# A change to a kernel

A Trainium2 kernel in raw Bass. Each change is traced through the code before it is run; then its result is given, and at the end why.

## The inputs

The reference program's inputs, by name, type and shape:

~~~text
x: float32 [4, 256, 256]
cond_1024: float32 [4, 128]
L0_cond_W3: float32 [128, 256]
L0_cond_b3: float32 [256]
L0_cond_W2: float32 [256, 256]
L0_cond_b2: float32 [256]
L0_ffn_ln_w: float32 [256]
L0_ffn_ff_ln_w: float32 [256]
L0_ffn_wq: float32 [256, 2048]
L0_ffn_wk: float32 [256, 512]
L0_ffn_wv: float32 [256, 512]
L0_ffn_wo: float32 [2048, 256]
L0_ffn_wg: float32 [256, 16]
L0_ffn_w1: float32 [16, 256, 256]
L0_ffn_w3: float32 [16, 256, 256]
L0_ffn_w2: float32 [16, 256, 256]
~~~

## The kernel

This version passes the check below. Parts that the changes do not touch are left out, as marked.

~~~python
from contextlib import ExitStack
import numpy as np
import concourse.bass as bass
from concourse import mybir
from concourse.alu_op_type import AluOpType as ALU
F32 = mybir.dt.float32
F32R = mybir.dt.float32r
BF16 = mybir.dt.bfloat16
ACT = mybir.ActivationFunctionType
X = mybir.AxisListType.X
P = 128
B, S, D = 4, 256, 256
NT = B * S // P
KD = D // P
HEADS, KV, HD = 32, 8, 64
GH = HEADS // KV
E, TOPK = 16, 4
EPS = 1e-5
QKV = GH * HD + 2 * HD
ROT = (GH + 1) * HD
WQ, WO = KD * QKV, 2 * D
EW = 3 * KD * D
BIG = 3.0e38
SMALL = dict(cond=0, b3=4, ln=6, ffln=8, wg=10, ident=42)
NSMALL = 170
def build(nc, small, w3, w2c, b2, xT, xn, rope, mask, attw, expw, out):
    with ExitStack() as outer:
        def sem(name):
            return outer.enter_context(nc.semaphore(name))
        def keep(name, shape, dt=F32):
            return outer.enter_context(nc.sbuf_tensor(name, shape, dt))
        sm = keep("sm", [P, NSMALL])
        ident = sm[:, SMALL["ident"]:SMALL["ident"] + P]
        ident_bf = keep("ident_bf", [P, P], BF16)
        mask_sb = keep("mask_sb", [P, P], BF16)
        ones = keep("ones", [P, P])
        y = keep("y", [P, NT, D])
        actT_hi = keep("actT_hi", [P, KD, B * S], F32R)
        actT_lo = keep("actT_lo", [P, KD, B * S], F32R)
        ss = keep("ss", [P, 2, NT])
        var = keep("var", [P, 2, NT])
# ... lines 42 to 50 left out
        psum = outer.enter_context(nc.psum_tensor("psum", [P, 8, 512], F32))
        def tmp(name, shape, dt=F32):
            return keep(name, shape, dt)
        att_raw = tmp("att_raw", [P, WQ + WO])
        att_hi = tmp("att_hi", [P, 2, WQ + WO], F32R)
        att_lo = tmp("att_lo", [P, 2, WQ + WO], F32R)
        rope_sb = tmp("rope_sb", [P, 2, 2, ROT])
        rc = tmp("rc", [P, 2, ROT])
        rs_ = tmp("rs_", [P, 2, ROT])
        rot = tmp("rot", [P, 2, ROT + HD])
        qT_hi = tmp("qT_hi", [P, 2, S], F32R)
        qT_lo = tmp("qT_lo", [P, 2, S], F32R)
        kT_hi = tmp("kT_hi", [P, S], F32R)
        kT_lo = tmp("kT_lo", [P, S], F32R)
        v_hi = tmp("v_hi", [P, B, 2, 2, HD], F32R)
        v_lo = tmp("v_lo", [P, B, 2, 2, HD], F32R)
        prob = tmp("prob", [P, 2, 2, 3 * P])
        pT_hi = tmp("pT_hi", [P, 2, 2, 3 * P], F32R)
# ... lines 69 to 83 left out
        with ExitStack() as early:
            def etmp(name, shape, dt=F32):
                return early.enter_context(nc.sbuf_tensor(name, shape, dt))
# ... lines 87 to 101 left out
        with ExitStack() as late:
            def etmp(name, shape, dt=F32):
                return late.enter_context(nc.sbuf_tensor(name, shape, dt))
# ... lines 105 to 111 left out
        w2_in = sem("w2_in")
# ... lines 113 to 120 left out
        ones_set = sem("ones_set")
        qemb_ps = sem("qemb_ps")
        pre_dve = sem("pre_dve")
        w2h_set = sem("w2h_set")
        w2_split = sem("w2_split")
# ... lines 126 to 138 left out
        attw_split = sem("attw_split")
        attwo_split = sem("attwo_split")
        atth_set = sem("atth_set")
        proj_ps = sem("proj_ps")
        rope_mul = sem("rope_mul")
        vh_set = sem("vh_set")
        vl_set = sem("vl_set")
# ... lines 146 to 180 left out
        PJ, QT, PV = 4, 6, 7
        S_BANK, PT_BANK = 0, 2
        NORM_BANK = (7, 3, 7, 3, 4, 6, 4, 6)
        LOGT_BANK, LOGIT_BANK = (7, 5), 4
        LAST = 4 * KV - 1
        def before(g, b):
            return (g, b - 1) if b else (g - 1, B - 1)
        def after(g, b):
            return (g, b + 1) if b < B - 1 else (g + 1, 0)
        def run_steps(eng, step):
            for b in range(B):
                step(0, b, b >= 1, b >= 2, True)
            with eng.Fori(1, KV - 1) as g:
                for b in range(B):
                    step(g, b, True, True, True)
            for b in range(B):
                step(KV - 1, b, True, True, b < B - 1)
        def wait(eng, s, count):
            if not isinstance(count, int) or count > 0:
                eng.wait_ge(s, count)
        @block.sync
        def _(sp):
# ... lines 203 to 205 left out
            for b in range(B):
                sp.dma_start(xTs[:, :, b * S:(b + 1) * S], xv[b]).then_inc(x_in[b], 16)
                if b == 0:
                    sp.dma_start(w2_raw[:, :, :], w2c.rearrange("(k p) n -> p k n", p=P)).then_inc(w2_in, 16)
                    sp.dma_start(b2_sb[:, 0:D], b2).then_inc(cond_in, 16)
                    sp.dma_start(b2_sb[:, D:], b2).then_inc(cond_in, 16)
            sp.dma_start(att_raw[:, :], attw[0]).then_inc(attw_in, 16)
            sp.dma_start(rope_sb[:, :, :, :], rope).then_inc(rope_in, 16)
            sp.dma_start(mask_sb[:, :], mask).then_inc(mask_in, 16)
            for e in range(2):
                sp.dma_start(exp_raw[:, e, :], expw[e]).then_inc(expw_in[e], 16)
            with sp.Fori(1, KV) as g:
                sp.wait_ge(attwo_split, g)
                sp.dma_start(att_raw[:, :], attw[g]).then_inc(attw_in, 16)
            sp.wait_ge(proj_ps, 8 * KV)
            sp.dma_start(x_sb[:, :, :], xn.rearrange("(t p) d -> p t d", p=P)).then_inc(xn_in, 16)
            with sp.Fori(1, E // 2) as ep:
                for par in range(2):
                    sp.wait_ge(expw_split, 2 * ep + par - 1)
                    sp.dma_start(exp_raw[:, par, :], expw[2 * ep + par]).then_inc(expw_in[par], 16)
            ov = out.rearrange("(t p) d -> p t d", p=P)
            for c in range(4):
                sp.wait_ge(acc_set, 4 * (E - 1) + c + 1)
                sp.dma_start(ov[:, 2 * c:2 * c + 2, :], y[:, 2 * c:2 * c + 2, :]).then_inc(stored, 16)
            sp.wait_ge(stored, 64)
        @block.tensor
        def _(pe):
            def three(out_ap, sh, sl, mh, ml, start, stop):
                pe.matmul(out_ap, sh, mh, start=start, stop=False)
                pe.matmul(out_ap, sh, ml, start=False, stop=False)
                return pe.matmul(out_ap, sl, mh, start=False, stop=stop)
            pe.wait_ge(small_in, 16)
            pe.wait_ge(cond_in, 48)
            for k in range(KD):
                mm = pe.matmul(psum[:, 4, k * B:(k + 1) * B], w3_sb[:, k * P:(k + 1) * P],
                               sm[:, 0:B], start=True, stop=True)
            mm.then_inc(qemb_ps, 1)
            pe.wait_ge(w2_split, 1)
            for b in range(B):
                for part in range(2):
                    pe.matmul(psum[:, b, :], ones_r[0:1, :], b2_parts[:, part, :], start=part == 0, stop=False)
            pe.wait_ge(w2_split, 2)
            for b in range(B):
                pe.wait_ge(xql_set, b + 1)
                for t in range(2):
                    tok = slice(b * S + t * P, b * S + (t + 1) * P)
                    for k in range(KD):
                        mm = three(psum[:, b, t * D:(t + 1) * D], actT_hi[:, k, tok], actT_lo[:, k, tok],
                                   w2_hi[:, k, :], w2_lo[:, k, :], False, t == 1 and k == KD - 1)
                mm.then_inc(cond_ps, 1)
            def norm_T(n):
                pe.wait_ge(hn_set, n + 1)
                if n % B >= 2:
                    pe.wait_ge(hl_set, n - 1)
                elif n == 1:
                    pe.wait_ge(y_set, B)
                for k in range(KD):
                    for t in range(2):
                        mm = pe.transpose(psum[:, NORM_BANK[n], k * S + t * P:k * S + (t + 1) * P],
                                          hn[:, n % 2, t, k * P:(k + 1) * P], ident)
                mm.then_inc(hnT_ps, 1)
            def proj(g, b, t):
                i = 4 * g + b
                if t == 0:
                    pe.wait_ge(attw_split, g + 1)
                    wait(pe, qkl_set, i)
                else:
                    wait(pe, x1_set, i - 3)
                if isinstance(g, int) and g == 0:
                    pe.wait_ge(hl_set, b + 1)
                tok = slice(b * S + t * P, b * S + (t + 1) * P)
                for k in range(KD):
                    w = slice(k * QKV, (k + 1) * QKV)
                    mm = three(psum[:, PJ + t, 0:QKV], hT_hi[:, k, tok], hT_lo[:, k, tok],
                               att_hi[:, g % 2, w], att_lo[:, g % 2, w], k == 0, k == KD - 1)
                mm.then_inc(proj_ps, 1)
            def qkT(g, b):
                i = 4 * g + b
                pe.wait_ge(rope_add, i + 1)
                pe.wait_ge(vl_set, 2 * i + 2)
                for p in range(2):
                    for t in range(2):
                        pe.transpose(psum[:, QT, p * S + t * P:p * S + (t + 1) * P],
                                     rot[:, t, p * P:(p + 1) * P], ident)
                for t in range(2):
                    mm = pe.transpose(psum[:, PJ, t * P:(t + 1) * P], rot[:, t, 2 * P:3 * P], ident)
                mm.then_inc(qkT_ps, 1)
            def scores(g, b, p):
                i = 4 * g + b
                m = 2 * i + p
                pe.wait_ge(qkl_set, i + 1)
                wait(pe, exp_set, m)
                if isinstance(g, int) and g == 0 and b == 0 and p == 0:
                    pe.wait_ge(mask_in, 16)
                    pe.wait_ge(consts_set, 1)
                for t in range(2):
                    keys, cols = slice(0, (t + 1) * P), slice(t * P, t * P + (t + 1) * P)
                    q = slice(t * P, (t + 1) * P)
                    for n, (qs, ks) in enumerate(((qT_hi, kT_hi), (qT_hi, kT_lo), (qT_lo, kT_hi))):
                        for h in range(2):
                            r = slice(h * HD, (h + 1) * HD)
                            pe.matmul(psum[:, S_BANK + h, cols], qs[r, p, q], ks[r, keys],
                                      start=n == 0, stop=False)
                    for h in range(2):
                        mm = pe.matmul(psum[:, S_BANK + h, 2 * t * P:(2 * t + 1) * P], ident_bf[:, :],
                                       mask_sb[:, :], start=False, stop=True)
                mm.then_inc(score_ps, 1)
            def probT(g, b, p):
                m = 2 * (4 * g + b) + p
                pe.wait_ge(norm_set, m + 1)
                wait(pe, pTl_set, m)
                if isinstance(g, int) and m == 0:
                    pe.wait_ge(hl_set, B)
                for h in range(2):
                    for blk in range(3):
                        mm = pe.transpose(psum[:, PT_BANK + h, blk * P:(blk + 1) * P],
                                          prob[:, p, h, blk * P:(blk + 1) * P], ident)
                mm.then_inc(pT_ps, 1)
            def value(g, b, p):
                m = 2 * (4 * g + b) + p
                pe.wait_ge(pTl_set, m + 1)
                wait(pe, ol_set, m)
                pv = psum[:, PV, :].rearrange("p (h s) -> p h s", h=2)
                for kt in range(2):
                    pt = slice(2 * kt * P, 2 * kt * P + S - kt * P)
                    mm = three(pv[:, :, kt * P:S],
                               v_hi[:, b, kt, :, :].rearrange("p a e -> p (a e)"),
                               v_lo[:, b, kt, :, :].rearrange("p a e -> p (a e)"),
                               pT_hi[:, p, :, pt], pT_lo[:, p, :, pt], kt == 0, kt == 1)
                mm.then_inc(pv_ps, 1)
            def output(g, b):
                i = 4 * g + b
                pe.wait_ge(ol_set, 2 * i + 2)
                pe.wait_ge(attwo_split, g + 1)
                wait(pe, x1_set, i)
                for t in range(2):
                    q = slice(t * P, (t + 1) * P)
                    for p in range(2):
                        w = slice(WQ + p * D, WQ + (p + 1) * D)
                        mm = three(psum[:, PJ + 1, t * D:(t + 1) * D], oT_hi[:, b % 2, p, q], oT_lo[:, b % 2, p, q],
                                   att_hi[:, g % 2, w], att_lo[:, g % 2, w], p == 0, p == 1)
                mm.then_inc(wo_ps, 1)
            norm_T(0)
            proj(0, 0, 0)
            proj(0, 0, 1)
            norm_T(1)
            qkT(0, 0)
            norm_T(2)
            norm_T(3)
            def step(g, b, has1, has2, more):
                nxt, prv = after(g, b), before(g, b)
                scores(g, b, 0)
                if more:
                    proj(*nxt, 0)
                    proj(*nxt, 1)
                if has1:
                    probT(*prv, 1)
                    value(*prv, 0)
                scores(g, b, 1)
                if more:
                    qkT(*nxt)
                if has1:
                    value(*prv, 1)
                probT(g, b, 0)
                if has2:
                    output(*before(*prv))
# ... lines 372 to 380 left out
            def router():
                pe.wait_ge(pre_pool, 3)
                pe.wait_ge(x1_set, 4 * KV)
                for hf in range(2):
                    tok = slice(hf * 512, (hf + 1) * 512)
                    for k in range(KD):
                        w = wg2[:, k, :, :].rearrange("p a e -> p (a e)")
                        pe.matmul(psum[0:2 * E, LOGT_BANK[hf], :], w, actT_hi[:, k, tok], start=k == 0, stop=False)
                        mm = pe.matmul(psum[0:2 * E, LOGT_BANK[hf], :], w, actT_lo[:, k, tok],
                                       start=False, stop=k == KD - 1)
                mm.then_inc(logit_ps, 1)
            def router_T():
                pe.wait_ge(logT_set, 1)
                for tile in range(NT):
                    mm = pe.transpose(psum[:, LOGIT_BANK, tile * 2 * E:(tile + 1) * 2 * E],
                                      logT[:, tile * P:(tile + 1) * P], sm[0:2 * E, SMALL["ident"]:SMALL["ident"] + 2 * E])
                mm.then_inc(logitT_ps, 1)
            def up(e, par, hf, q):
                u = 4 * e + 2 * hf + q
# ... lines 400 to 405 left out
                for w, s in ((0, up1_ps), (1, up3_ps)):
                    for k in range(KD):
                        c = slice((w * KD + k) * D + q * P, (w * KD + k) * D + (q + 1) * P)
                        mm = three(psum[:, 2 * q + w, :], exp_hi[:, par, c], exp_lo[:, par, c],
                                   actT_hi[:, k, tok], actT_lo[:, k, tok], k == 0, k == KD - 1)
                    mm.then_inc(s, 1)
            def down(e, par, hf):
                j = 2 * e + hf
# ... lines 414 to 416 left out
                for c in range(2):
                    wait(pe, acc_set, 2 * j - 3 + c)
                    for tt in range(2):
                        tok = slice((2 * c + tt) * P, (2 * c + tt + 1) * P)
                        for q in range(2):
                            w = slice((2 * KD + q) * D, (2 * KD + q + 1) * D)
                            mm = three(psum[:, 4 + 2 * hf + c, tt * D:(tt + 1) * D],
                                       aT_hi[:, hf, q, tok], aT_lo[:, hf, q, tok],
                                       exp_hi[:, par, w], exp_lo[:, par, w], q == 0, q == 1)
                    mm.then_inc(down_ps, 1)
            def halves(ep, first):
                for par in range(2):
# ... lines 429 to 451 left out
        def _(act):
            def colsum(b):
                act.wait_ge(x_in[b], 16)
                for k in range(KD):
                    tok = slice(b * S, (b + 1) * S)
                    ins = act.activation(hT_hi[:, k, tok], xTs[:, k, tok], ACT.Copy,
                                         accum_out=vsum[:, b, k:k + 1])
                ins.then_inc(xsum_set, 1)
            def cond_hi(b):
                tok = slice(b * S, (b + 1) * S)
                act.wait_ge(vq_set, b + 1)
                for k in range(KD):
                    ins = act.activation(actT_hi[:, k, tok], xTs[:, k, tok], ACT.Identity,
                                         scale=qs[:, k, b:b + 1], bias=vq[:, b, k:k + 1])
                ins.then_inc(xqh_set, 1)
            def squares(n):
                b = n % B
                for t in range(2):
                    ins = act.activation(junk[:, t, :], y[:, 2 * b + t, :], ACT.Square,
                                         accum_out=ss[:, n // B, 2 * b + t:2 * b + t + 1])
                ins.then_inc(sq_set, 1)
            def root(n):
                b = n % B
                c = (slice(None), n // B, slice(2 * b, 2 * b + 2))
                act.wait_ge(sq_set, n + 1)
                act.activation(rstd[c], ss[c], ACT.Sqrt, scale=1.0 / D, bias=eps[:, :]).then_inc(std_set, 1)
            def norm_hi(n):
                b = n % B
                tok = slice(b * S, (b + 1) * S)
                dst = hT_hi if n < B else actT_hi
                w = SMALL["ln"] if n < B else SMALL["ffln"]
                act.wait_ge(hnT_ps, n + 1)
                for k in range(KD):
                    ins = act.activation(dst[:, k, tok], psum[:, NORM_BANK[n], k * S:(k + 1) * S], ACT.Copy,
                                         scale=sm[:, w + k:w + k + 1])
                ins.then_inc(hh_set, 1)
            def cond_out(b):
                act.wait_ge(cond_ps, b + 1)
                act.activation(y[:, 2 * b:2 * b + 2, :], psum[:, b, :].rearrange("p (t d) -> p t d", t=2),
                               ACT.Relu).then_inc(y_set, 1)
                act.wait_ge(y_set, b + 1)
            act.wait_ge(ones_set, 3)
            act.activation(root_eps[:, :], eps[:, :], ACT.Sqrt)
            colsum(0)
# ... lines 496 to 516 left out
            norm_hi(1)
            act.activation(ident_bf[:, :], ident, ACT.Copy).then_inc(consts_set, 1)
            def exps(g, b, p):
                m = 2 * (4 * g + b) + p
                act.wait_ge(max_set, m + 1)
                wait(act, pT_ps, m - 1)
                for t in range(2):
                    c = slice(t * P, t * P + (t + 1) * P)
                    for h in range(2):
                        ins = act.activation(prob[:, p, h, c], psum[:, S_BANK + h, c], ACT.Exp,
                                             bias=nmax[:, p, t, h:h + 1], accum_out=rsum[:, p, t, h:h + 1])
                ins.then_inc(exp_set, 1)
            def probT_hi(g, b, p):
                m = 2 * (4 * g + b) + p
                act.wait_ge(pT_ps, m + 1)
                wait(act, pv_ps, m - 1)
                act.activation(pT_hi[:, p, :, :], psum[:, PT_BANK:PT_BANK + 2, 0:3 * P], ACT.Copy)\
                   .then_inc(pTh_set, 1)
            def value_hi(g, b, p):
                i = 4 * g + b
                act.wait_ge(pv_ps, 2 * i + p + 1)
                wait(act, wo_ps, i - 1)
                for h in range(2):
                    r = slice(h * HD, (h + 1) * HD)
                    ins = act.activation(oT_hi[r, b % 2, p, :], psum[r, PV, h * S:(h + 1) * S], ACT.Copy)
                ins.then_inc(oh_set, 1)
            def qk_hi(g, b):
                i = 4 * g + b
                act.wait_ge(qkT_ps, i + 1)
                act.activation(qT_hi[:, :, :], psum[:, QT, :].rearrange("p (a s) -> p a s", a=2), ACT.Copy)
                act.activation(kT_hi[:, :], psum[:, PJ, 0:S], ACT.Copy).then_inc(qkh_set, 1)
            def residual_root(n):
                act.wait_ge(x1_set, 4 * (KV - 1) + n - B + 1)
                squares(n)
                root(n)
            qk_hi(0, 0)
            norm_hi(2)
            norm_hi(3)
            def step(g, b, has1, has2, more):
                prv = before(g, b)
                exps(g, b, 0)
                if has1:
                    probT_hi(*prv, 1)
                    value_hi(*prv, 0)
                if more:
                    qk_hi(*after(g, b))
                exps(g, b, 1)
                if not more:
                    residual_root(4)
                if has1:
                    value_hi(*prv, 1)
                probT_hi(g, b, 0)
            run_steps(act, step)
            probT_hi(KV - 1, B - 1, 1)
            value_hi(KV - 1, B - 1, 0)
            residual_root(5)
            value_hi(KV - 1, B - 1, 1)
            norm_hi(4)
            residual_root(6)
# ... lines 576 to 579 left out
            def unit(e, hf, q):
                u = 4 * e + 2 * hf + q
                j = 2 * e + hf
                act.wait_ge(up1_ps, u + 1)
                wait(act, prod_set, u - 1)
                act.activation(sil[:, q, :], psum[:, 2 * q, :], ACT.Silu).then_inc(sil_set, 1)
                act.wait_ge(prod_set, u + 1)
                wait(act, down_ps, 2 * j - 2)
                act.activation(aT_hi[:, hf, q, :], prod[:, q, :], ACT.Copy).then_inc(ah_set, 1)
            unit(0, 0, 0)
            unit(0, 0, 1)
            act.wait_ge(logit_ps, 1)
            for hf in range(2):
                ins = act.activation(logT[:, hf * 512:(hf + 1) * 512], psum[0:2 * E, LOGT_BANK[hf], :], ACT.Copy)
            ins.then_inc(logT_set, 1)
            unit(0, 1, 0)
# ... lines 596 to 603 left out
        def _(dve):
            count = [0]
            def chain(ins):
                count[0] += 1
                ins.then_inc(pre_dve, 1)
                dve.wait_ge(pre_dve, count[0])
            dve.memset(ones[:, :], 1.0).then_inc(ones_set, 1)
            dve.memset(eps[:, :], EPS).then_inc(ones_set, 1)
            dve.memset(logit[:, :, E:E + 4], BIG).then_inc(ones_set, 1)
            dve.wait_ge(qemb_ps, 1)
            for k in range(KD):
# ... lines 615 to 617 left out
            def cond_in_sum(b):
                tok = slice(b * S, (b + 1) * S)
                dve.wait_ge(xsum_set, b + 1)
                dve.tensor_tensor(vq[:, b, :], vsum[:, b, :], qemb[:, :, b], ALU.mult).then_inc(vq_set, 1)
                for k in range(KD):
                    ins = dve.tensor_scalar(xa[:, k, tok], xTs[:, k, tok], float(S), vsum[:, b, k:k + 1],
                                            ALU.mult, ALU.add)
                chain(ins)
            def cond_lo(b):
                tok = slice(b * S, (b + 1) * S)
                dve.wait_ge(xqh_set, b + 1)
                for k in range(KD):
                    ins = dve.scalar_tensor_tensor(out=actT_lo[:, k, tok], in0=xa[:, k, tok],
                                                   scalar=qemb[:, k, b:b + 1],
                                                   in1=actT_hi[:, k, tok].bitcast(F32),
                                                   op0=ALU.mult, op1=ALU.subtract)
                ins.then_inc(xql_set, 1)
# ... lines 635 to 642 left out
            def normed(n):
                b = n % B
                c = (slice(None), n // B, slice(2 * b, 2 * b + 2))
                dve.wait_ge(sq_set, n + 1)
                dve.tensor_scalar(var[c], ss[c], 1.0 / D, EPS, ALU.mult, ALU.add)
                dve.wait_ge(std_set, n + 1)
                chain(dve.reciprocal(rstd[c], rstd[c]))
                chain(dve.scalar_tensor_tensor(out=nt1[c], in0=rstd[c], scalar=-0.5, in1=rstd[c],
                                               op0=ALU.mult, op1=ALU.mult))
                chain(dve.tensor_tensor(nt1[c], nt1[c], var[c], ALU.mult))
                chain(dve.scalar_tensor_tensor(out=rstd[c], in0=nt1[c], scalar=1.5, in1=rstd[c],
                                               op0=ALU.add, op1=ALU.mult))
                wait(dve, hnT_ps, n - 1)
                for t in range(2):
                    ins = dve.tensor_scalar(hn[:, n % 2, t, :], y[:, 2 * b + t, :],
                                            rstd[:, n // B, 2 * b + t:2 * b + t + 1], None, ALU.mult)
                ins.then_inc(hn_set, 1)
            def norm_lo(n):
                b = n % B
                tok = slice(b * S, (b + 1) * S)
                hi, lo = (hT_hi, hT_lo) if n < B else (actT_hi, actT_lo)
                w = SMALL["ln"] if n < B else SMALL["ffln"]
                dve.wait_ge(hh_set, n + 1)
                for k in range(KD):
                    ins = dve.scalar_tensor_tensor(out=lo[:, k, tok], in0=psum[:, NORM_BANK[n], k * S:(k + 1) * S],
                                                   scalar=sm[:, w + k:w + k + 1],
                                                   in1=hi[:, k, tok].bitcast(F32),
                                                   op0=ALU.mult, op1=ALU.subtract)
                ins.then_inc(hl_set, 1)
            normed(0)
            normed(1)
            norm_lo(0)
            normed(2)
            def columns(g, b, t):
                i = 4 * g + b
                dve.wait_ge(proj_ps, 2 * i + t + 1)
                if isinstance(g, int) and g == 0 and b == 0 and t == 0:
                    dve.wait_ge(rope_in, 16)
                wait(dve, rope_add, i)
                dve.tensor_tensor(rc[:, t, :], psum[:, PJ + t, 0:ROT], rope_sb[:, 0, t, :], ALU.mult)
                dve.tensor_tensor(rs_[:, t, :], psum[:, PJ + t, 0:ROT], rope_sb[:, 1, t, :], ALU.mult)\
                   .then_inc(rope_mul, 1)
                val = psum[:, PJ + t, None, ROT:QKV].to_broadcast([P, 2, HD])
                dve.tensor_copy(v_hi[:, b, t, :, :], val).then_inc(vh_set, 1)
                dve.wait_ge(vh_set, 2 * i + t + 1)
                dve.tensor_tensor(v_lo[:, b, t, :, :], val, v_hi[:, b, t, :, :].bitcast(F32),
                                  ALU.subtract).then_inc(vl_set, 1)
            def qk_lo(g, b):
                dve.wait_ge(qkh_set, 4 * g + b + 1)
                dve.tensor_tensor(qT_lo[:, :, :], psum[:, QT, :].rearrange("p (a s) -> p a s", a=2),
                                  qT_hi[:, :, :].bitcast(F32), ALU.subtract)
                dve.tensor_tensor(kT_lo[:, :], psum[:, PJ, 0:S], kT_hi[:, :].bitcast(F32), ALU.subtract)\
                   .then_inc(qkl_set, 1)
            def maxima(g, b, p):
                m = 2 * (4 * g + b) + p
                dve.wait_ge(score_ps, m + 1)
                for t in range(2):
                    ins = dve.tensor_reduce(nmax[:, p, t, :],
                                            psum[:, S_BANK:S_BANK + 2, t * P:t * P + (t + 1) * P],
                                            X, ALU.max, negate=True)
                ins.then_inc(max_set, 1)
            def inverse(g, b, p):
                dve.wait_ge(exp_set, 2 * (4 * g + b) + p + 1)
                dve.reciprocal(rinv[:, p, :, :], rsum[:, p, :, :]).then_inc(inv_set, 1)
            def probT_lo(g, b, p):
                dve.wait_ge(pTh_set, 2 * (4 * g + b) + p + 1)
                dve.tensor_tensor(pT_lo[:, p, :, :], psum[:, PT_BANK:PT_BANK + 2, 0:3 * P],
                                  pT_hi[:, p, :, :].bitcast(F32), ALU.subtract).then_inc(pTl_set, 1)
            def value_lo(g, b, p):
                dve.wait_ge(oh_set, 2 * (4 * g + b) + p + 1)
                for h in range(2):
                    r = slice(h * HD, (h + 1) * HD)
                    ins = dve.tensor_tensor(oT_lo[r, b % 2, p, :], psum[r, PV, h * S:(h + 1) * S],
                                            oT_hi[r, b % 2, p, :].bitcast(F32), ALU.subtract)
                ins.then_inc(ol_set, 1)
            def residual(g, b):
                dve.wait_ge(wo_ps, 4 * g + b + 1)
                yb = y[:, 2 * b:2 * b + 2, :]
                dve.tensor_tensor(yb, psum[:, PJ + 1, :].rearrange("p (t d) -> p t d", t=2), yb, ALU.add)\
                   .then_inc(x1_set, 1)
            columns(0, 0, 0)
            columns(0, 0, 1)
            norm_lo(1)
            normed(3)
            qk_lo(0, 0)
            norm_lo(2)
            norm_lo(3)
            def step(g, b, has1, has2, more):
                nxt, prv = after(g, b), before(g, b)
                maxima(g, b, 0)
                if more:
                    columns(*nxt, 0)
                    columns(*nxt, 1)
                inverse(g, b, 0)
                if has1:
                    probT_lo(*prv, 1)
                    value_lo(*prv, 0)
                maxima(g, b, 1)
                if more:
                    qk_lo(*nxt)
                inverse(g, b, 1)
                if has1:
                    value_lo(*prv, 1)
                probT_lo(g, b, 0)
                if not more:
                    normed(4)
                if has2:
                    residual(*before(*prv))
            run_steps(dve, step)
            probT_lo(KV - 1, B - 1, 1)
            value_lo(KV - 1, B - 1, 0)
            normed(5)
# ... lines 755 to 763 left out
            def shifted_logits():
                dve.wait_ge(logitT_ps, 1)
                lg = psum[:, LOGIT_BANK, 0:NT * 2 * E].rearrange("p (t a e) -> p t e a", t=NT, a=2)
                dve.tensor_reduce(logit[:, :, 0:E], lg, X, ALU.add).then_inc(logit_set, 1)
                dve.wait_ge(logit_set, 1)
                for tile in range(NT):
                    ins = dve.max(top[:, tile, :], logit[:, tile, 0:E])
                chain(ins)
                chain(dve.tensor_tensor(expl[:, :, :], logit[:, :, 0:E], top[:, :, 0:1].to_broadcast([P, NT, E]),
                                        ALU.subtract))
                dve.memset(top[:, :, TOPK:8], BIG).then_inc(lshift, 1)
                dve.wait_ge(lshift, 1)
            def choose():
                for tile in range(NT):
                    ins = dve.match_replace(left[:, tile, :], top[:, tile, :], logit[:, tile, :], -BIG)
                chain(ins)
                chain(dve.tensor_tensor(chosen[:, :, :], left[:, :, 0:E], logit[:, :, 0:E], ALU.not_equal))
                dve.wait_ge(lexp, 1)
                chain(dve.tensor_tensor(chosen[:, :, :], chosen[:, :, :], expl[:, :, :], ALU.mult))
                chain(dve.tensor_reduce(gsum[:, :], chosen[:, :, :], X, ALU.add))
                chain(dve.reciprocal(gsum[:, :], gsum[:, :]))
                chain(dve.tensor_tensor(gates[:, :, :], chosen[:, :, :],
                                        gsum[:, :, None].to_broadcast([P, NT, E]), ALU.mult))
            def product(e, hf, q):
                u = 4 * e + 2 * hf + q
                dve.wait_ge(sil_set, u + 1)
                dve.wait_ge(up3_ps, u + 1)
                wait(dve, ah_set, u - 1)
                dve.tensor_tensor(prod[:, q, :], psum[:, 2 * q + 1, :], sil[:, q, :], ALU.mult)\
                   .then_inc(prod_set, 1)
                dve.wait_ge(ah_set, u + 1)
                dve.tensor_tensor(aT_lo[:, hf, q, :], prod[:, q, :], aT_hi[:, hf, q, :].bitcast(F32),
                                  ALU.subtract).then_inc(al_set, 1)
            def accumulate(e, hf):
                j = 2 * e + hf
                for c in range(2):
                    dve.wait_ge(down_ps, 2 * j + c + 1)
                    for tt in range(2):
                        tile = 4 * hf + 2 * c + tt
                        ins = dve.scalar_tensor_tensor(out=y[:, tile, :],
                                                       in0=psum[:, 4 + 2 * hf + c, tt * D:(tt + 1) * D],
                                                       scalar=gates[:, tile, bass.ds(e, 1)], in1=y[:, tile, :],
                                                       op0=ALU.mult, op1=ALU.add)
                    ins.then_inc(acc_set, 1)
            def expert(e, first):
                for hf in range(2):
                    product(e, hf, 0)
                    if first and hf:
                        shifted_logits()
                    product(e, hf, 1)
                    if first and hf:
                        choose()
                        dve.wait_ge(xadd_set, 1)
                    if hf:
                        accumulate(e, 0)
                    elif not first:
                        accumulate(e - 1, 1)
            expert(0, True)
            with dve.Fori(1, E) as e:
                expert(e, False)
            accumulate(E - 1, 1)
        @block.gpsimd
        def _(pool):
            n_self = [0]
            def chain(ins):
                n_self[0] += 1
                ins.then_inc(pre_pool, 1)
                pool.wait_ge(pre_pool, n_self[0])
            def times_one(dst, src, shape):
                return pool.tensor_tensor(dst, src, ones[:, 0:1].to_broadcast(shape), ALU.mult)
            def split(hi, lo, raw, shape, hi_set, count):
                ones_n = ones[0:shape[0], 0:1] if len(shape) == 2 else ones[:, 0:1, None]
                pool.tensor_tensor(hi, raw, ones_n.to_broadcast(shape), ALU.mult).then_inc(hi_set, 1)
                pool.wait_ge(hi_set, count)
                return pool.tensor_tensor(lo, raw, hi.bitcast(F32), ALU.subtract)
            def split_proj(g):
                pool.wait_ge(attw_in, 16 * (g + 1))
                if not isinstance(g, int) or g > 1:
                    pool.wait_ge(proj_ps, 8 * (g - 1))
                split(att_hi[:, g % 2, 0:WQ], att_lo[:, g % 2, 0:WQ], att_raw[:, 0:WQ], [P, WQ], atth_set, 2 * g + 1)\
                    .then_inc(attw_split, 1)
            def split_out(g):
                if not isinstance(g, int) or g > 1:
                    pool.wait_ge(wo_ps, 4 * (g - 1))
                split(att_hi[:, g % 2, WQ:], att_lo[:, g % 2, WQ:], att_raw[:, WQ:], [P, WO], atth_set, 2 * g + 2)\
                    .then_inc(attwo_split, 1)
            pool.wait_ge(ones_set, 1)
            pool.wait_ge(cond_in, 48)
            pool.tensor_tensor(ones_r[:, :], ones[0:1, :], ones[0:1, :], ALU.mult)
            split(b2_parts[:, 0, :], b2_parts[:, 1, :], b2_sb[:, :], [1, 2 * D], w2h_set, 1).then_inc(w2_split, 1)
            pool.wait_ge(w2_in, 16)
            split(w2_hi[:, :, :], w2_lo[:, :, :], w2_raw[:, :, :], [P, KD, D], w2h_set, 2).then_inc(w2_split, 1)
            split_proj(0)
            split_out(0)
            wg = sm[:, SMALL["wg"]:SMALL["wg"] + KD * E].rearrange("p (k e) -> p k e", k=KD)
            pool.wait_ge(small_in, 16)
            chain(times_one(wg2[:, 0, 0, :], wg[:, 0, :], [P, E]))
            chain(times_one(wg2[:, 1, 0, :], wg[:, 1, :], [P, E]))
            chain(pool.tensor_tensor(wg2[:, :, 1, :], wg, wg2[:, :, 0, :].bitcast(F32), ALU.subtract))
            def rope(g, b):
                i = 4 * g + b
                wait(pool, qkT_ps, i)
                for t in range(2):
                    pool.wait_ge(rope_mul, 2 * i + t + 1)
                    c = rc[:, t, :].rearrange("p (h a e) -> p h a e", a=2, e=HD // 2)
                    s = rs_[:, t, :].rearrange("p (h a e) -> p h a e", a=2, e=HD // 2)
                    r = rot[:, t, :].rearrange("p (h a e) -> p h a e", a=2, e=HD // 2)
                    for a in range(2):
                        pool.tensor_tensor(r[:, 0:GH + 1, a, :], c[:, :, a, :], s[:, :, 1 - a, :], ALU.add)
                        ins = pool.tensor_tensor(r[:, GH + 1, a, :], c[:, GH, a, :], s[:, GH, 1 - a, :], ALU.add)
                ins.then_inc(rope_add, 1)
            def normalise(g, b, p):
                pool.wait_ge(inv_set, 2 * (4 * g + b) + p + 1)
                for t in range(2):
                    w = (t + 1) * P
                    pr = prob[:, p, :, t * P:t * P + w]
                    ins = pool.tensor_tensor(pr, pr, rinv[:, p, t, :, None].to_broadcast([P, 2, w]), ALU.mult)
                ins.then_inc(norm_set, 1)
            rope(0, 0)
            def step(g, b, has1, has2, more):
                if more:
                    rope(*after(g, b))
                normalise(g, b, 0)
                normalise(g, b, 1)
                if not (isinstance(g, int) and g == KV - 1):
                    if b == 1:
                        split_proj(g + 1)
                    elif b == 2:
                        split_out(g + 1)
                elif b % 2:
                    exp_split_lo(b // 2, b // 2)
                else:
                    exp_split_hi(b // 2, b // 2)
            def exp_split_hi(e, par):
                pool.wait_ge(expw_in[par], 16 * (e // 2 + 1) if isinstance(e, int) else 8 * (e - par) + 16)
                wait(pool, down_ps, 4 * (e - 1))
                times_one(exp_hi[:, par, :], exp_raw[:, par, :], [P, EW]).then_inc(exph_set, 1)
            def exp_split_lo(e, par):
                pool.wait_ge(exph_set, e + 1)
                pool.tensor_tensor(exp_lo[:, par, :], exp_raw[:, par, :], exp_hi[:, par, :].bitcast(F32),
                                   ALU.subtract).then_inc(expw_split, 1)
            run_steps(pool, step)
            pool.wait_ge(xn_in, 16)
            pool.wait_ge(hn_set, 2 * B)
            pool.tensor_tensor(y[:, :, :], y[:, :, :], x_sb[:, :, :], ALU.add).then_inc(xadd_set, 1)
            with pool.Fori(1, E // 2) as ep:
                for par in range(2):
                    exp_split_hi(2 * ep + par, par)
                    exp_split_lo(2 * ep + par, par)
def kernel(x, cond_1024, L0_cond_W3, L0_cond_b3, L0_cond_W2, L0_cond_b2, L0_ffn_ln_w, L0_ffn_ff_ln_w,
# ... lines 914 to 917 left out
    def a(v):
        return np.asarray(v)
    def cols(v):
        return a(v).reshape(KD, P).T
    def rows(w):
        w = a(w)
        return w.reshape(-1, P, w.shape[-1]).transpose(1, 0, 2)
    xf = a(x).reshape(B * S, D)
    small = np.concatenate([a(cond_1024).T, cols(L0_cond_b3), cols(L0_ffn_ln_w), cols(L0_ffn_ff_ln_w),
                            rows(L0_ffn_wg).reshape(P, KD * E), np.eye(P, dtype=np.float32)], axis=1)
    wq = rows(L0_ffn_wq).reshape(P, KD, KV, GH * HD)
    wk = rows(L0_ffn_wk).reshape(P, KD, KV, HD)
    wv = rows(L0_ffn_wv).reshape(P, KD, KV, HD)
    qkv = np.concatenate([wq, wk, wv], axis=3).transpose(2, 0, 1, 3).reshape(KV, P, WQ)
    wo = a(L0_ffn_wo).reshape(KV, 2, P, D).transpose(0, 2, 1, 3).reshape(KV, P, WO)
    attw = np.concatenate([qkv, wo], axis=2)
    expw = np.stack([a(w).reshape(E, KD, P, D).transpose(0, 2, 1, 3) for w in (L0_ffn_w1, L0_ffn_w3, L0_ffn_w2)],
# ... lines 935 to 947 left out
    for name, v in data.items():
        v = np.ascontiguousarray(v)
        arrays["in_" + name] = v
        args[name] = nc.dram_tensor("in_" + name, v.shape, mybir.dt.from_np(v.dtype), kind="ExternalInput").ap()
    res = nc.dram_tensor("res", (B * S, D), F32, kind="ExternalOutput").ap()
# ... lines 953 to 956 left out
~~~

## The check

Each version is built for the chip and then run in the instruction-level simulator with its race detector on. The run must end, and the outputs must be finite and agree with the reference within bounds. A version can fail by a data race, a semaphore race, a deadlock, NaN or inf, wrong values, a read of memory that it has not written, or a refusal by the build. The simulator fills memory that was never written with NaN and refuses most reads of bytes that still belong to an earlier tile. The race detector takes semaphore waits and drains, with what follows from them, as order. Queue order serves between TensorE's matmuls and transposes, except in the row-tile case below; on another engine it does not order a compute instruction's write after an earlier compute instruction's read, whatever the distance. It also counts as data races, when nothing orders them, two engines on one PSUM bank and 32-partition quadrant, reads included; two matmuls from different row tiles of one tiling mode into one bank and quadrant; and two Pool instructions in which different Q7 cores both read or both write the same 16 partitions, the cores being counted from each operand's start partition. A wait on an engine's compute instruction covers its earlier compute instructions. Most reads of SBUF or PSUM bytes last written under another tensor's name are refused, padding included.

## Change 1, to the kernel above

~~~diff
--- before.py
+++ after.py
@@ -21,6 +21,7 @@
 WQ, WO = KD * QKV, 2 * D
 EW = 3 * KD * D
 BIG = 3.0e38
+WARM = 8
 SMALL = dict(cond=0, b3=4, ln=6, ffln=8, wg=10, ident=42)
 NSMALL = 170
 def build(nc, small, w3, w2c, b2, xT, xn, rope, mask, attw, expw, out):
@@ -234,24 +235,26 @@
                 pe.matmul(out_ap, sh, mh, start=start, stop=False)
                 pe.matmul(out_ap, sh, ml, start=False, stop=False)
                 return pe.matmul(out_ap, sl, mh, start=False, stop=stop)
+            pe.wait_ge(ones_set, 1)
+            for n in range(WARM):
+                pe.matmul(psum[:, 6, 0:P], ones[:, :], ones[:, :], start=True, stop=True)
             pe.wait_ge(small_in, 16)
             pe.wait_ge(cond_in, 48)
             for k in range(KD):
                 mm = pe.matmul(psum[:, 4, k * B:(k + 1) * B], w3_sb[:, k * P:(k + 1) * P],
                                sm[:, 0:B], start=True, stop=True)
             mm.then_inc(qemb_ps, 1)
-            pe.wait_ge(w2_split, 1)
-            for b in range(B):
-                for part in range(2):
-                    pe.matmul(psum[:, b, :], ones_r[0:1, :], b2_parts[:, part, :], start=part == 0, stop=False)
-            pe.wait_ge(w2_split, 2)
-            for b in range(B):
+            def cond_product(b):
+                pe.wait_ge(w2_split, 1)
                 pe.wait_ge(xql_set, b + 1)
                 for t in range(2):
                     tok = slice(b * S + t * P, b * S + (t + 1) * P)
                     for k in range(KD):
-                        mm = three(psum[:, b, t * D:(t + 1) * D], actT_hi[:, k, tok], actT_lo[:, k, tok],
-                                   w2_hi[:, k, :], w2_lo[:, k, :], False, t == 1 and k == KD - 1)
+                        three(psum[:, b, t * D:(t + 1) * D], actT_hi[:, k, tok], actT_lo[:, k, tok],
+                              w2_hi[:, k, :], w2_lo[:, k, :], t == 0 and k == 0, False)
+                pe.wait_ge(w2_split, 2)
+                for part in range(2):
+                    mm = pe.matmul(psum[:, b, :], ones_r[0:1, :], b2_parts[:, part, :], start=False, stop=part == 1)
                 mm.then_inc(cond_ps, 1)
             def norm_T(n):
                 pe.wait_ge(hn_set, n + 1)
@@ -282,7 +285,7 @@
             def qkT(g, b):
                 i = 4 * g + b
                 pe.wait_ge(rope_add, i + 1)
-                pe.wait_ge(vl_set, 2 * i + 2)
+                pe.wait_ge(vl_set, i + 1)
                 for p in range(2):
                     for t in range(2):
                         pe.transpose(psum[:, QT, p * S + t * P:p * S + (t + 1) * P],
@@ -345,7 +348,11 @@
                         mm = three(psum[:, PJ + 1, t * D:(t + 1) * D], oT_hi[:, b % 2, p, q], oT_lo[:, b % 2, p, q],
                                    att_hi[:, g % 2, w], att_lo[:, g % 2, w], p == 0, p == 1)
                 mm.then_inc(wo_ps, 1)
+            cond_product(0)
+            cond_product(1)
+            cond_product(2)
             norm_T(0)
+            cond_product(3)
             proj(0, 0, 0)
             proj(0, 0, 1)
             norm_T(1)
@@ -540,6 +547,13 @@
                     r = slice(h * HD, (h + 1) * HD)
                     ins = act.activation(oT_hi[r, b % 2, p, :], psum[r, PV, h * S:(h + 1) * S], ACT.Copy)
                 ins.then_inc(oh_set, 1)
+            def values_hi(g, b):
+                i = 4 * g + b
+                act.wait_ge(proj_ps, 2 * i + 2)
+                for t in range(2):
+                    ins = act.activation(v_hi[:, b, t, :, :],
+                                         psum[:, PJ + t, None, ROT:QKV].to_broadcast([P, 2, HD]), ACT.Copy)
+                ins.then_inc(vh_set, 1)
             def qk_hi(g, b):
                 i = 4 * g + b
                 act.wait_ge(qkT_ps, i + 1)
@@ -549,12 +563,15 @@
                 act.wait_ge(x1_set, 4 * (KV - 1) + n - B + 1)
                 squares(n)
                 root(n)
+            values_hi(0, 0)
             qk_hi(0, 0)
             norm_hi(2)
             norm_hi(3)
             def step(g, b, has1, has2, more):
                 prv = before(g, b)
                 exps(g, b, 0)
+                if more:
+                    values_hi(*after(g, b))
                 if has1:
                     probT_hi(*prv, 1)
                     value_hi(*prv, 0)
@@ -682,11 +699,13 @@
                 dve.tensor_tensor(rc[:, t, :], psum[:, PJ + t, 0:ROT], rope_sb[:, 0, t, :], ALU.mult)
                 dve.tensor_tensor(rs_[:, t, :], psum[:, PJ + t, 0:ROT], rope_sb[:, 1, t, :], ALU.mult)\
                    .then_inc(rope_mul, 1)
-                val = psum[:, PJ + t, None, ROT:QKV].to_broadcast([P, 2, HD])
-                dve.tensor_copy(v_hi[:, b, t, :, :], val).then_inc(vh_set, 1)
-                dve.wait_ge(vh_set, 2 * i + t + 1)
-                dve.tensor_tensor(v_lo[:, b, t, :, :], val, v_hi[:, b, t, :, :].bitcast(F32),
-                                  ALU.subtract).then_inc(vl_set, 1)
+            def values_lo(g, b):
+                dve.wait_ge(vh_set, 4 * g + b + 1)
+                for t in range(2):
+                    ins = dve.tensor_tensor(v_lo[:, b, t, :, :],
+                                            psum[:, PJ + t, None, ROT:QKV].to_broadcast([P, 2, HD]),
+                                            v_hi[:, b, t, :, :].bitcast(F32), ALU.subtract)
+                ins.then_inc(vl_set, 1)
             def qk_lo(g, b):
                 dve.wait_ge(qkh_set, 4 * g + b + 1)
                 dve.tensor_tensor(qT_lo[:, :, :], psum[:, QT, :].rearrange("p (a s) -> p a s", a=2),
@@ -722,6 +741,7 @@
                    .then_inc(x1_set, 1)
             columns(0, 0, 0)
             columns(0, 0, 1)
+            values_lo(0, 0)
             norm_lo(1)
             normed(3)
             qk_lo(0, 0)
@@ -733,6 +753,7 @@
                 if more:
                     columns(*nxt, 0)
                     columns(*nxt, 1)
+                    values_lo(*nxt)
                 inverse(g, b, 0)
                 if has1:
                     probT_lo(*prv, 1)
@@ -831,30 +852,37 @@
                 pool.wait_ge(pre_pool, n_self[0])
             def times_one(dst, src, shape):
                 return pool.tensor_tensor(dst, src, ones[:, 0:1].to_broadcast(shape), ALU.mult)
-            def split(hi, lo, raw, shape, hi_set, count):
-                ones_n = ones[0:shape[0], 0:1] if len(shape) == 2 else ones[:, 0:1, None]
-                pool.tensor_tensor(hi, raw, ones_n.to_broadcast(shape), ALU.mult).then_inc(hi_set, 1)
-                pool.wait_ge(hi_set, count)
-                return pool.tensor_tensor(lo, raw, hi.bitcast(F32), ALU.subtract)
-            def split_proj(g):
+            def split_proj_hi(g):
                 pool.wait_ge(attw_in, 16 * (g + 1))
                 if not isinstance(g, int) or g > 1:
                     pool.wait_ge(proj_ps, 8 * (g - 1))
-                split(att_hi[:, g % 2, 0:WQ], att_lo[:, g % 2, 0:WQ], att_raw[:, 0:WQ], [P, WQ], atth_set, 2 * g + 1)\
-                    .then_inc(attw_split, 1)
-            def split_out(g):
+                times_one(att_hi[:, g % 2, 0:WQ], att_raw[:, 0:WQ], [P, WQ]).then_inc(atth_set, 1)
+            def split_proj_lo(g):
+                pool.wait_ge(atth_set, 2 * g + 1)
+                pool.tensor_tensor(att_lo[:, g % 2, 0:WQ], att_raw[:, 0:WQ], att_hi[:, g % 2, 0:WQ].bitcast(F32),
+                                   ALU.subtract).then_inc(attw_split, 1)
+            def split_out_hi(g):
                 if not isinstance(g, int) or g > 1:
                     pool.wait_ge(wo_ps, 4 * (g - 1))
-                split(att_hi[:, g % 2, WQ:], att_lo[:, g % 2, WQ:], att_raw[:, WQ:], [P, WO], atth_set, 2 * g + 2)\
-                    .then_inc(attwo_split, 1)
+                times_one(att_hi[:, g % 2, WQ:], att_raw[:, WQ:], [P, WO]).then_inc(atth_set, 1)
+            def split_out_lo(g):
+                pool.wait_ge(atth_set, 2 * g + 2)
+                pool.tensor_tensor(att_lo[:, g % 2, WQ:], att_raw[:, WQ:], att_hi[:, g % 2, WQ:].bitcast(F32),
+                                   ALU.subtract).then_inc(attwo_split, 1)
             pool.wait_ge(ones_set, 1)
+            def split(hi, lo, raw, ones_n, count):
+                pool.tensor_tensor(hi, raw, ones_n, ALU.mult).then_inc(w2h_set, 1)
+                pool.wait_ge(w2h_set, count)
+                pool.tensor_tensor(lo, raw, hi.bitcast(F32), ALU.subtract).then_inc(w2_split, 1)
+            pool.wait_ge(w2_in, 16)
+            split(w2_hi[:, :, :], w2_lo[:, :, :], w2_raw[:, :, :], ones[:, 0:1, None].to_broadcast([P, KD, D]), 1)
             pool.wait_ge(cond_in, 48)
             pool.tensor_tensor(ones_r[:, :], ones[0:1, :], ones[0:1, :], ALU.mult)
-            split(b2_parts[:, 0, :], b2_parts[:, 1, :], b2_sb[:, :], [1, 2 * D], w2h_set, 1).then_inc(w2_split, 1)
-            pool.wait_ge(w2_in, 16)
-            split(w2_hi[:, :, :], w2_lo[:, :, :], w2_raw[:, :, :], [P, KD, D], w2h_set, 2).then_inc(w2_split, 1)
-            split_proj(0)
-            split_out(0)
+            split(b2_parts[:, 0, :], b2_parts[:, 1, :], b2_sb[:, :], ones[0:1, 0:1].to_broadcast([1, 2 * D]), 2)
+            split_proj_hi(0)
+            split_proj_lo(0)
+            split_out_hi(0)
+            split_out_lo(0)
             wg = sm[:, SMALL["wg"]:SMALL["wg"] + KD * E].rearrange("p (k e) -> p k e", k=KD)
             pool.wait_ge(small_in, 16)
             chain(times_one(wg2[:, 0, 0, :], wg[:, 0, :], [P, E]))
@@ -886,10 +914,7 @@
                 normalise(g, b, 0)
                 normalise(g, b, 1)
                 if not (isinstance(g, int) and g == KV - 1):
-                    if b == 1:
-                        split_proj(g + 1)
-                    elif b == 2:
-                        split_out(g + 1)
+                    (split_proj_hi, split_proj_lo, split_out_hi, split_out_lo)[b](g + 1)
                 elif b % 2:
                     exp_split_lo(b // 2, b // 2)
                 else:
~~~

### Trace

1. The diff in order.
 - Constant `WARM = 8`.
 - PE: a wait on `ones_set`, then eight fp32 matmuls of `ones` into bank 6.
 - PE: `cond_product(b)` into banks 0..3; the start moves from the bias to the first product, and the `w2_split` waits swap.
 - `qkT`: the `vl_set` wait goes from `2 * i + 2` to `i + 1`.
 - PE prologue: `cond_product(3)` now comes after `norm_T(0)`.
 - ACT: new `values_hi`, which reads banks 4 and 5, writes `v_hi` and increments `vh_set`. It is called once in the prologue and in each step with `more`.
 - DVE: `columns` loses its v part; new `values_lo` reads banks 4 and 5 and `v_hi`, and increments `vl_set`.
 - Pool: the attention split is cut into four parts, one per `b`; the w2 split now precedes the b2 split.

2. Warm matmuls. The operand `ones` is [P, P] fp32 in SBUF and the output is 128 fp32 columns of bank 6. `ones_set` is incremented by three DVE memsets, and the first of them is the one on `ones`. A wait for 1 therefore covers those bytes. Bank 6 is next written by `qkT` on the same engine, and ACT reads it only after `qkT_ps`. No printed early line of another engine touches bank 6.

3. Does `cond_product` accumulate correctly? For b=0, t=0, k=0 the first matmul has start=True on columns 0:256. The Trainium skill (PSUM page) says that such a matmul clears the bits of the whole 2 KiB bank in the quadrants it writes. The two others of that `three`, and those of k=1, add. For t=1, k=0 the flag is False on columns 256:512; the bits there are clear, so the matmul overwrites, and the later ones add. Both bias matmuls cover 512 columns whose bits are all set, so they add. The sum equals the old one.

4. Inputs of that product. On Pool, w2 comes first: `w2h_set` reaches 1, the wait is met, and lo gives `w2_split` 1. Then `ones_r` is written and b2 is split with `w2h_set` 2 and `w2_split` 2. PE waits for 1 before reading `w2_hi` and `w2_lo`, and for 2 before `ones_r` and `b2_parts`. The wait for 2 covers the earlier `ones_r` write. `xql_set` at b+1 covers `actT_lo`, and through DVE's `xqh_set` wait also `actT_hi`.

5. Can `norm_T(0)` ahead of `cond_product(3)` block? It waits `hn_set` 1, which comes from `normed(0)`, which needs `sq_set` 1 and `std_set` 1 from ACT. If ACT ran `cond_out(3)` before `root(0)`, there would be a cycle: `cond_out(3)` needs `cond_ps` 4, which is behind `norm_T(0)`. The ACT order (lines 496 to 516) and part of the DVE order (635 to 642) are left out, so this stays open and is not guessed at. `norm_T(0)` writes bank 7, apart from bank 3. `norm_T(1)` writes bank 3 and still waits `y_set` 4.

6. Counts of `vh_set` and `vl_set`. Each goes up once per (g, b). `values_hi` for i=0 gives 1, and `values_lo` waits `4 * g + b + 1` = 1, then gives `vl_set` 1; `qkT(0,0)` waits 1. At g=3, b=2, i=14, each count is 15 and is waited as 15. The last, i=31, is produced in step (7,2) and waited as 32. The values agree, and each semaphore has one incrementing engine.

7. Overwrite of `v_hi[:, b]`. `values_hi(g,b)` writes what `value(g-1,b,1)` read. ACT waits `proj_ps` for i, and the proj of i sits on PE in step i-1, whereas `value` for i-4 sat in step i-3, earlier in PE order. A wait on an engine's compute instruction covers its earlier compute instructions, so that write is ordered after the read.

8. Who reads banks 4 and 5 after a projection? DVE's `columns` does `dve.tensor_tensor(rc[:, t, :], psum[:, PJ + t, 0:ROT], ...)` and the same for `rs_`, then increments `rope_mul`. ACT's `values_hi` reads `psum[:, PJ + t, None, ROT:QKV]`. ROT = 5*64 = 320 and QKV = 384, so the columns are disjoint, but bank 4+t and all four quadrants are shared. The Trainium skill (PSUM page) counts two engines in one bank and quadrant as a collision, even when both only read and their columns are disjoint. The question is whether anything orders them.

9. First trip. DVE's `columns(0,0,0)` waits `proj_ps` 1, `rope_in` 16 and nothing for `rope_add` 0; `columns(0,0,1)` waits `proj_ps` 2. ACT's `values_hi(0,0)` waits `proj_ps` 2 only. ACT's preceding `norm_hi(1)` waits `hnT_ps` 2, which comes from `norm_T(1)`; that waits `hn_set` 2 and `y_set` 4, and DVE's `normed(1)` precedes `columns`. So ACT holds no wait on a DVE instruction at or after `columns`. In the other direction, DVE first waits on `vh_set` in `values_lo`, after both `columns`. Neither order is established: bank 4, and likewise bank 5, is read by both engines unordered.

10. Middle trip g=3, b=1, next i=14. ACT runs `exps(3,1,0)`, waiting `max_set` 27, given by `maxima(3,1,0)`, which precedes `columns(3,2,*)`. Then `values_hi(3,2)` waits `proj_ps` 30. DVE's `columns(3,2,1)` waits `proj_ps` 30 as well. Both are released by the same matmul. `rope_mul` is waited on only by Pool. In the last such trip, (7,2) leading to (7,3), the pattern is the same with `proj_ps` 64. The old code had both reads on DVE, so this pair is new.

11. The other new pair, ACT `values_hi` and DVE `values_lo`, is ordered by `vh_set`. `qkT` overwrites bank 4 after `vl_set` i+1, which covers DVE's reads and, through `vh_set`, ACT's. `output` on bank 5 follows `qkT` in PE order.

12. Attention split in four. Step (g,0) does proj hi of g+1: `attw_in` 16*(g+2), `proj_ps` 8g. Step 1 waits `atth_set` 2(g+1)+1, step 2 waits `wo_ps` 4g, step 3 waits `atth_set` 2(g+1)+2. At g=0 this gives 3 and 4, matching the prologue's 2 plus one each. `attw_split` g+2 arrives in step (g,1), before `proj(g+1,0)` in PE step (g,3). `wo_ps` 4g completes in PE step (g,1), which does not need Pool's step 2. SP's reload waits for `attwo_split` g+1, so `att_raw` is not overwritten between the parts.

13. Weighing. The ACT and DVE reads of banks 4 and 5 lack any order in the very first projection and in every later one, on printed lines alone. The possible prologue cycle of step 5 would come earlier but rests on unseen lines. Arithmetic and counts hold elsewhere. The forecast is a PSUM bank conflict between `values_hi` and `columns`, reported as a data race.

Verdict before the run: it fails with a data race (chance of passing: 4 in 100).

### Result

The version failed with a data race.

~~~text
PsumBankConflict: PSUM bank conflict (core 0): Activation READ(psum) and the earlier DVE READ(psum) both use PSUM bank 4, partitions 0-31, and nothing orders them: the earlier instruction is DVE instruction #51 and engine Activation is only synchronized with DVE instructions through #42.
Prior Instruction I-2898 : DVE TensorTensor out=[dt.float32@rs__set:[[640, 128], [1, 320]]] in=[dt.float32@psum_set+2048:[[4096, 128], [1, 320]], dt.float32@rope_sb_set+640:[[1280, 128], [1, 320]]] op=AluOpType.mult  update:S[rope_mul]++1
Current Instruction I-2242 : ACT Activation wait:S[proj_ps]>=2 out=[dt.float32r@v_hi_set:[[1024, 128], [1, 128]]] in=[dt.float32@psum_set+2368:[[4096, 128], [0, 2], [1, 64]], 0, 1, 0] func=ActivationFunctionType.Copy 
~~~

## Trying a fix

Steps 8 and 9 found it: DVE #51 is the `rs_` product of `columns(0,0,0)` at offset 2048, bank 4; ACT's `values_hi(0,0)` reads 2368 = 2048 + ROT after only `proj_ps>=2`, with DVE known through #42. The repair needs a wait on `rope_mul`, both tiles.

~~~diff
--- before.py
+++ after.py
@@ -551,4 +551,5 @@
                 i = 4 * g + b
                 act.wait_ge(proj_ps, 2 * i + 2)
+                act.wait_ge(rope_mul, 2 * i + 2)
                 for t in range(2):
                     ins = act.activation(v_hi[:, b, t, :, :],
~~~

`columns` increments `rope_mul` twice per projection, so `2 * i + 2` covers both tiles' reads of banks 4 and 5; `values_lo` already follows through `vh_set`. The new risk is a cycle, but both `columns` calls precede the DVE wait on `vh_set`, and their other inputs need no later ACT work. In the prologue `qk_hi(0, 0)` already depended on them. A fault hidden later in the run remains possible, though the printed counts agree. Chance of passing: 90 in 100.

The patched version passed the check.

The run confirms the cure in the simulator; the patched version was not run on a chip. ACT now reads banks 4 and 5 after the reads in both `columns` calls. This gives up a legal overlap of ACT on bank 4 with DVE on bank 5. The kept `proj_ps` wait adds no order, because `rope_mul` at the same count implies it. No part of the change is undone, and the printed code shows no other place to mend.

## Why change 1 failed

The deciding rule is in the check's text and on the Trainium skill's PSUM page: two engines must not use one bank and quadrant at the same time, reads included, and the check reports such a pair when nothing orders it.

Before the change, `tensor_copy` into `v_hi` stood on DVE behind the `rc` and `rs_` products, so one engine did all these reads.

A chip would be harmed where the reads overlap in time: that page measured error 1004 and wrong data for a ScalarE read beside a VectorE read.

The trace in hindsight. Step 9 decided it, on the rule quoted in step 8. The message confirms the pair in bank 4; the same conflict in bank 5 and in later trips (step 10) follows from the code, but no run reported it.

`values_lo` waits on `vh_set` and increments `vl_set`, as step 6 counts it.

Step 12 is false in "SP's reload waits for `attwo_split` g+1". The parts there split group g+1, and the load that overwrites their `att_raw` is that of group g+2, which waits for `attwo_split` g+2. The conclusion holds.

Step 5 left the cycle around `cond_out(3)` open on left-out lines. The patched version keeps that order and passes, so there is no such deadlock. The run showed no second fault.

To carry over. When a read of a PSUM bank moves to another engine, look for an order, through waits and what follows from them, between it and every access by another engine in that bank and quadrant, reads and disjoint columns included; a shared wait on the producing matmul orders neither reader against the other.
